# A change to a kernel

A Trainium2 kernel in raw Bass. Each change is traced through the code before it is run; then its result is given, and at the end why.

## The inputs

From the reference program:

~~~python
kernel_name = 'mk_gnn_preln_d4_gnn_r32_9c6296'
~~~

The reference program's inputs, by name, type and shape:

~~~text
x: float32 [3125, 128]
src: int32 [50000]
dst: int32 [50000]
edge_attr_16: float32 [50000, 16]
edge_attr_4: float32 [50000, 4]
edge_attr_8: float32 [50000, 8]
node_type_4: int32 [3125]
L1_gnn_W1: float32 [160, 128]
L1_gnn_b1: float32 [128]
L1_gnn_W2: float32 [128, 128]
L1_gnn_b2: float32 [128]
L2_gnn_W_l: float32 [128, 128]
L2_gnn_b_l: float32 [128]
L2_gnn_W_r: float32 [128, 128]
L2_gnn_b_r: float32 [128]
L2_gnn_att: float32 [4, 32]
L2_gnn_bias: float32 [128]
L3_gnn_W_up_s: float32 [32, 32]
L3_gnn_W_up_v: float32 [32, 32]
L3_gnn_W_r1: float32 [8, 8]
L3_gnn_W_r2: float32 [8, 128]
L3_gnn_W_dn_s: float32 [64, 64]
L3_gnn_W_dn_v: float32 [64, 32]
L3_gnn_W_sk_s: float32 [4, 32, 64]
L3_gnn_W_sk_v: float32 [4, 32, 32]
~~~

## The kernel

This version passes the check below. Parts that the changes do not touch are left out, as marked.

~~~python
from contextlib import ExitStack
import concourse.bass as bass
from concourse import mybir
F32 = mybir.dt.float32
BF16 = mybir.dt.bfloat16
I32 = mybir.dt.int32
F32R = mybir.dt.float32r
ALU = mybir.AluOpType
ACT = mybir.ActivationFunctionType
AX = mybir.AxisListType.X
P = 128
NODES, D = 3125, 128
# ... lines 13 to 15 left out
NT = -(-EDGES // P)
NV = NT + NBLK - 1
VB = 5
NB = NV // VB
# ... lines 20 to 25 left out
LAST = ((NB - 1) % DEPTH, (NB - 1) // DEPTH)
VG = -(-NV // P)
VW = VG * P
# ... lines 29 to 36 left out
FIRST = 5
# ... lines 38 to 46 left out
SUBS = NPAD // SUBW
# ... lines 48 to 51 left out
SBLK = -(-SLOTS // PER_BLK)
OBLK = SBLK - NBLK
NVA = NT + SUBS - 1
AV = 7
AB = -(-NVA // AV)
GA = -(-(NVA + 1) // P)
# ... lines 58 to 61 left out
RING = 3
# ... lines 63 to 66 left out
NSRC = 448
# ... lines 68 to 76 left out
assert GRP * NSRC >= NODES and all((s * 73 + 36) >> 11 == s * SUBW // NSRC for s in range(SUBS))
assert NB * VB == NV and (NB - PEEL) % DEPTH == 0 and AV <= BANKS - 1 and AB * AV < GA * P and SLOTS % 2 == 0 and NVA == NT + SUBS - 1 and SPAN * P <= 4096 and SUBS % PER_BLK == 0 and OBLK == 2 and OVER < P
def gnn_program(nc, x, edge_ids, last_dst, edge_attrs, species, w1a, w1b, b1, w2, row_params, wlr, wup,
                wr1, wr2, wdn_a, wdn_b, wsk, out):
    ctx = ExitStack()
    with ctx:
# ... lines 83 to 102 left out
        with nc.sbuf_tensor("ALL_R", [P, ALL_W], F32R) as ALL_R:
# ... lines 104 to 109 left out
        with nc.sbuf_tensor("HOT_R", [P, 2 * VB * NSRC], F32R) as HOT_R:
# ... lines 111 to 113 left out
        EI = place("EI", [P, 5, VW])
# ... lines 115 to 127 left out
        block_words = sb("block_words", [1, NB], I32)
# ... lines 129 to 132 left out
        iota_h = sb("iota_h", [P, NSRC + P], mybir.dt.int16)
# ... lines 134 to 160 left out
        def view(t, offset, dims, parts=P, dt=None):
            t, at = t if isinstance(t, tuple) else (t, 0)
            width = 1
            for n in t.shape[1:]:
                width *= n
            return bass.AP(t, offset + at, [[width, parts]] + [list(d) for d in dims])
        def adj(slot):
            return lambda c, m: exact((RX, slot * ABLK + c * m), [[1, m]])
        def first_adj(b):
            at = b % RING * P if b < NBLK else (RING + b - NBLK) * P
            return lambda c, m: exact((RX, c * WIDE + at), [[1, m]])
        H0 = view(HB, 0, [[HW, NBLK], [1, HW]])
        HIGH0_AT = 2 * VB * NSRC
# ... lines 174 to 184 left out
        def sel_tile(m):
            return EI, m % SEL_RING * P
        def exact(at, dims, parts=P):
            tensor, offset = at
            name = [n for n, u in (("HB", HB), ("RX", RX), ("SCR", SCR), ("AT", AT), ("EI", EI), ("G", G), ("begins", begins)) if u is tensor][0]
# ... lines 190 to 197 left out
        KS = view(OH, 0, [[NVA + 1, 2], [1, NVA + 1]])
        WORD_AT = RING * ABLK
# ... lines 200 to 206 left out
        WIDE = (RING * PER_BLK + OVER) * SUBW
        KEY_AT = 22 * (NV + 1)
        assert NBLK * WIDE <= SIZES["RX"][1] + NPAD + 1280 and ROWS * (NV + 1) - KEY_AT >= 16 * KEYS // 2
        assert all((m * 171 >> 12) == m // (RING * PER_BLK) for m in range(SUBS))
# ... lines 211 to 225 left out
        holds, used = [None] * RING, [-1] * RING
        for i in range(LAYERS):
            nodes = list(range(NBLK)) if i % 2 else list(range(NBLK - 1, -1, -1))
            for b in list(range(NBLK, SBLK)) + nodes:
                n = len(STEPS)
                fetch, last = 0, -1
                if n < FIRST:
                    STEPS.append((i, b, None, 0, -1))
                    continue
                if b not in holds:
                    r = min(range(RING), key=lambda q: used[q])
                    last, holds[r] = max(used[r], FIRST - 1), b
# ... lines 238 to 243 left out
        stored = lambda r: len(range(r, SBLK, RING))
        SPREAD = FULL - FIRST
        BATCH_OF = [list(range(NB * (n - FIRST) // SPREAD, NB * (n + 1 - FIRST) // SPREAD)) if FIRST <= n < FULL else [] for n in range(N_STEP)]
        assert sum(BATCH_OF, []) == list(range(NB))
# ... lines 248 to 258 left out
        assert 2 * NSRC + LA <= 1280
# ... lines 260 to 274 left out
        def fill_copy(f):
            g, j = FILLS[f]
            n = 1 if j == 1 else 4
            if j < 2:
                w = P
                dst = view(EI, 4 * j * VW + g * P, [[VW, n], [1, w]])
# ... lines 281 to 285 left out
        def hot_src(p, q):
            return HOT_R[:, (p * VB + q) * NSRC:(p * VB + q + 1) * NSRC]
# ... lines 288 to 376 left out
        assert SKIP_STEP * (NBLK + 1) < NB - DEPTH
# ... lines 378 to 384 left out
        def s(name):
            if name not in S:
                S[name] = sem(name)
            return S[name]
        block = ctx.enter_context(nc.Block())
        def batches(eng, body):
            for k in range(NB):
                body(k, k % DEPTH, k // DEPTH)
        uses = lambda p: (NB - 1 - p) // DEPTH + 1
# ... lines 394 to 410 left out
        def _(sp):
# ... lines 412 to 418 left out
            sp.dma_start(rowi[:, 2 * NT:2 * NT + VW], block_of_visit.rearrange("g v -> (g v)").rearrange("(o n) -> o n", o=1)).then_inc(s("blocks_in"), 16)
# ... lines 420 to 433 left out
            for b in range(SBLK):
                copied = sp.value_load(store_words[0:1, b:b + 1], min_val=PER_BLK // 2, max_val=SLOTS // 2) if b < NBLK else SLOTS // 2
                sp.wait_ge(s("pair_copied"), copied)
                at = b % RING * P if b < NBLK else (RING + b - NBLK) * P
                m = ROWS_OF[b]
                sp.dma_start(adjacency[b][:, 0:NBLK * m].rearrange("p (c n) -> p c n", c=NBLK), wide(at, m).bitcast(F32)).then_inc(s(f"block_moved{b % RING}"), 16)
            for r in range(RING):
                sp.wait_ge(s(f"block_moved{r}"), 16 * stored(r))
            sp.wait_ge(s("vectors_moved"), 16)
            for n, (i, b, slot, fetch, last) in enumerate(STEPS):
                if n == 2 * SBLK + RING + 1:
                    sp.wait_ge(s("block_updated"), 2 * NBLK)
                    sp.dma_start(view(AT, (SH + 1) * (NV + 1), [[1, 3 * (NV + 1)]]), vector_rows).then_inc(s("vectors_moved"), 16)
                if fetch:
                    sp.wait_ge(s("block_summed"), last + 1)
                    m = NBLK * ROWS_OF[b]
                    sp.dma_start(exact((RX, slot * ABLK), [[1, m]]).bitcast(F32), adjacency[b][:, 0:m]).then_inc(s(f"block_moved{slot}"), 16)
# ... lines 451 to 457 left out
            sp.wait_ge(s("attrs_summed"), NB)
            sp.dma_start(view(AT, SPECIES_AT + NPAD + SPECIES * OUTW, [[1, VW]], 1).bitcast(I32),
                         block_of_visit.rearrange("g v -> (g v)").rearrange("(o n) -> o n", o=1)).then_inc(s("blocks_in"), 16)
            for i in range(2):
                src = XL
                for c in range(CHUNKS):
                    sp.wait_ge(s("table_ready"), CHUNKS * i + c + 1)
                    sp.dma_start(tables[i][c * CB * P:(c + 1) * CB * P, :].rearrange("(b p) d -> p b d", p=P),
                                 src[:, c * CB:(c + 1) * CB]).then_inc(s("table_written"), 16)
                if i == 0:
                    sp.wait_ge(s("attrs_summed"), NB)
                    sp.dma_start(view(AT, SPECIES_AT, [[1, NPAD]]).bitcast(I32), species.partition_broadcast(P)).then_inc(s("species_loaded"), 16)
                    sp.dma_start(view(AT, SKIP_AT, [[1, SPECIES * OUTW]]), wsk).then_inc(s("species_loaded"), 16)
                    sp.dma_start(radial, radial_rows.rearrange("v (a e) -> (v a) e", e=P)[0:RG * P, :].rearrange("(g p) e -> p g e", p=P)).then_inc(s("radial_loaded"), 16)
                    sp.wait_ge(s("radial_zeroed"), 1)
                    for j in range(VPG):
                        sp.dma_start(wr1_s[8 * j:8 * j + 8, 8 * j:8 * j + 8], wr1.rearrange("(a q) c -> a q c", q=VB)[:, 0, 0:8]).then_inc(s("radial_loaded"), 16)
                    for k in range(NS + DEPTH):
                        if k < NS:
                            if k >= DEPTH:
                                sp.wait_ge(s("z_hot"), k - DEPTH + 1)
                            w = SIZE[k] * P
                            sp.dma_start(near(k % DEPTH)[:, 0:w], dst_in_block[k * SB * P:k * SB * P + w].partition_broadcast(P)).then_inc(s(f"near_in{k % DEPTH}"), 16)
                        if k >= DEPTH:
                            n = k - DEPTH
                            slot, w = n % ROWS_RING, SIZE[n] * D
                            sp.wait_ge(s(f"score_gathered{slot}"), 16 * SB * (n // ROWS_RING) + 16 * SIZE[n])
                            sp.dma_start(gathered_rows[:, n * SB * D:n * SB * D + w], score_rows(slot).rearrange("p a b -> p (a b)")[:, 0:w]).then_inc(s(f"rows_stored{slot}"), 16)
                            for j in sums_at(n + 2):
                                load_rows(j)
                        if k == SP_HIDDEN:
                            sp.wait_ge(s("radial_hidden_ready"), RG // 2)
                            sp.dma_start(radial_hidden.rearrange("(g p) e -> p g e", p=P), radial).then_inc(s("hidden_stored"), 16)
                    for k in range(NS + 2, N_STEPS):
                        for j in sums_at(k):
                            load_rows(j)
                    for i in range(ROWS_RING):
                        sp.wait_ge(s(f"rows_stored{i}"), 16 * len(range(i, NS, ROWS_RING)))
                    sp.wait_ge(s("hidden_stored"), 16)
                if i == 1:
                    def load_hidden(k, p, m):
                        if late(k, DEPTH):
                            sp.wait_ge(s("conv_weights_made"), k - DEPTH + 1)
                        sp.dma_start(bc(SCR, CH_AT + p * P, [[1, P]], 8 * VB),
                                     radial_hidden[bass.ds(k * 8 * VB, 8 * VB), :]).then_inc(s(f"hidden_back{p}"), 16)
                    batches(sp, load_hidden)
            for piece_no, (b0, b1) in enumerate(END_PARTS):
                b1 = min(b1, NBLK - 1)
                sp.wait_ge(s("result_ready"), piece_no + 1)
                sp.dma_start(out[b0 * P:b1 * P, :].rearrange("(b p) d -> p b d", p=P), X[:, b0:b1, :]).then_inc(s("out_written"), 16)
            sp.dma_start(out[(NBLK - 1) * P:NODES, :], X[0:NODES - (NBLK - 1) * P, NBLK - 1, :]).then_inc(s("out_written"), 16)
            sp.wait_ge(s("out_written"), 16 * (len(END_PARTS) + 1))
            sp.wait_ge(s("table_written"), written(2))
        @block.gpsimd
        def _(pool):
            pool.memset(X[:, NBLK - 1, :], 0.0).then_inc(s("constants_made"), 1)
            pool.iota(iota_i[:], pattern=[[1, P]], base=0, channel_multiplier=0).then_inc(s("constants_made"), 1)
            pool.iota(tvi[:], pattern=[[P, VG]], base=0, channel_multiplier=1).then_inc(s("constants_made"), 1)
            pool.iota(stvi[:], pattern=[[P, GA]], base=0, channel_multiplier=1).then_inc(s("constants_made"), 1)
            pool.iota(rowi[:, NT:2 * NT], pattern=[[1, NT]], base=0, channel_multiplier=0).then_inc(s("constants_made"), 1)
            pool.memset(ident[:], 0.0).then_inc(s("constants_made"), 1)
            pool.memset(ones_row[:], 1.0).then_inc(s("constants_made"), 1)
            pool.memset(AT[:, 16:17, :], 1.0).then_inc(s("constants_made"), 1)
            pool.iota(iota_h[:, 0:NSRC], pattern=[[1, NSRC]], base=1, channel_multiplier=0).then_inc(s("constants_made"), 1)
            pool.iota(iota_h[:, NSRC:NSRC + P], pattern=[[1, P]], base=0, channel_multiplier=0).then_inc(s("constants_made"), 1)
            pool.memset(zeros_b[:], 0.0).then_inc(s("constants_made"), 1)
            pool.wait_ge(s("constants_made"), 6)
            pool.affine_select(out=ident[:], in_=ident[:], compare_op=ALU.not_equal, fill=1.0, base=0,
                               pattern=[[-1, P]], channel_multiplier=1).then_inc(s("constants_made"), 1)
            pool.wait_ge(s("pairs_found"), 1)
            for g in range(GA):
                at = bass.IndirectOffsetOnAxis(ap=stvi[:, g:g + 1], axis=0)
                pool.indirect_dma_start(built_ids(g), None, edge_ids, at).then_inc(s("built_ids_in"), 16)
            pool.wait_ge(s("tiles_found"), 1)
            for g in range(VG):
                at = bass.IndirectOffsetOnAxis(ap=tvi[:, g:g + 1], axis=0)
                pool.indirect_dma_start(id_rows(g), None, edge_ids, at).then_inc(s("ids_in"), 16)
            for g in range(VG):
                at = bass.IndirectOffsetOnAxis(ap=tvi[:, g:g + 1], axis=0)
                if g >= 2:
                    pool.wait_ge(s("fill_turned"), 5 * (g - 1))
                    pool.wait_ge(s(f"radial_rows_stored{g % 2}"), 16 * (g // 2))
# ... lines 540 to 545 stand in the diff
                if k >= ROWS_RING:
                    pool.wait_ge(s("z_read"), k - ROWS_RING + 1)
                    pool.wait_ge(s(f"rows_stored{i}"), 16 * m)
                for q in range(SIZE[k]):
                    v = SB * k + q
                    pool.indirect_dma_start(score_rows(i)[:, q], None, tables[0],
                                            bass.IndirectOffsetOnAxis(ap=src_idx[:, v:v + 1], axis=0)).then_inc(s(f"score_gathered{i}"), 16)
            pool.wait_ge(s("species_loaded"), 32)
            pool.tensor_copy(view(AT, SPECIES_AT, [[1, NPAD]]), view(AT, SPECIES_AT, [[1, NPAD]]).bitcast(I32)).then_inc(s("species_ready"), 1)
            for i, name in ((1, "conv"),):
                pool.wait_ge(s("table_written"), written(i + 1))
                def gather(k, p, m):
                    if late(k, DEPTH):
                        pool.wait_ge(s("messages_ready"), k - DEPTH + 1)
                    for q in range(VB):
                        pool.indirect_dma_start(G[:, p, q, :], None, tables[i],
                                                bass.IndirectOffsetOnAxis(ap=src_idx[:, VB * k + q:VB * k + q + 1], axis=0)
                                                ).then_inc(s(f"{name}_gathered{p}"), 16)
                batches(pool, gather)
        @block.scalar
        def _(act):
            load_all(act)
            def deviation(n):
                act.wait_ge(s("var_ready"), n + 1)
                act.activation(small[:, 4, :], small[:, 3, :], ACT.Sqrt).then_inc(s("std_ready"), 1)
            def norm_part(n):
                to = H0[:, :, 0:D] if n == 0 else H
                if n:
                    deviation(n)
                act.wait_ge(s("norm_scales"), n + 1)
                for b in range(4 * ACT_GROUPS):
                    ins = act.activation(to[:, b, :], X[:, b, :], ACT.Relu, bias=small[:, 2, b:b + 1], scale=small[:, 5, b:b + 1])
                    if b % 4 == 3:
                        ins.then_inc(s("normed_act"), 1)
            def copy_fills(first, last):
                for f in range(first, last):
                    act.wait_ge(s("fill_turned"), f + 1)
                    dst, src = fill_copy(f)
                    act.copy(dst, src).then_inc(s("fill_copied_act"), 1)
            act.wait_ge(s("constants_made"), 11)
            copy_fills(0, KINDS_AT)
            for g in range(GA):
                w = min(P, NVA + 1 - g * P)
                act.wait_ge(s("keys_turned"), g + 1)
                act.copy(KS[:, :, g * P:g * P + w], PS[:, key_bank(g), 0:2 * P].rearrange("p (j v) -> p j v", j=2)[:, :, 0:w]).then_inc(s("keys_copied"), 1)
            copy_fills(KINDS_AT, LAST_ATTRS)
            deviation(0)
            copy_fills(LAST_ATTRS, N_FILL)
            act.wait_ge(s("fill_copied_act"), N_FILL)
            zeros2 = view(zeros_b, 0, [[0, 2], [1, KEYS]])
            for j in range(BANKS // 2):
                act.copy(banks(j), zeros2).then_inc(s("banks_zeroed"), 2)
            norm_part(0)
            def copy_means(g):
                w = min(4, NBLK - 4 * g) * P
                act.wait_ge(s("means_turned"), g + 1)
                act.copy(view(SCR, g * 512, [[1, w]], 32), PS[0:32, 4 + g % 2, 0:w]).then_inc(s("mt_ready"), 1)
            def copy_picked(g):
                act.wait_ge(s("mt_ready"), 7 + g)
                act.wait_ge(s("src_means_picked"), g + 2)
                act.copy(view(SCR, g * NSRC, [[1, NSRC]], 16), PS[0:16, 6 + g % 2, 0:NSRC]).then_inc(s("mt_ready"), 1)
            def dst_hot(k):
                p = k % 2
                if k >= 2:
                    act.wait_ge(s("attrs_summed"), k - 1)
                act.copy(attr_parts(p)[:, :, 0:16], view(AT, VB * k, [[1, VB], [NV + 1, 16]]))
                for q in range(VB):
                    ins = act.activation(OHD(p)[:, q], iota[:], ACT.Abs, bias=view(EI, 3 * VW + VB * k + q, [[1, 1]]), scale=-1.0)
                ins = act.activation(hot_src(p, VB - 1), iota_h[:, 0:NSRC], ACT.Abs, bias=view(EI, 2 * VW + VB * k + VB - 1, [[1, 1]]), scale=-1.0)
                ins.then_inc(s("dst_hot"), 1)
                act.wait_ge(s("dst_hot"), 2 * k + 1)
                act.activation(hot_src(p, VB - 1), hot_src(p, VB - 1), ACT.Relu, bias=1.0, scale=-1.0)
                act.activation(OHD(p), OHD(p), ACT.Relu, bias=1.0, scale=-1.0).then_inc(s("dst_hot"), 1)
            def copy_low(n):
                i, b = STEPS[n][0:2]
                w = HW if i == 0 else D
                act.wait_ge(s("block_summed"), n + 1)
# ... lines 623 to 625 left out
            def select_over(n):
                i, b = STEPS[n][0:2]
                u = n - OBLK * (i + 1)
                if u >= 2:
                    act.wait_ge(s("block_summed"), (u - 2) // NBLK * SBLK + OBLK + (u - 2) % NBLK + 1)
# ... lines 631 to 636 left out
            for j in range(SLOTS // 2):
                word = act.value_load(pair_words[0:1, j:j + 1], min_val=0, max_val=(RING * PER_BLK + OVER) << 16)
                act.wait_ge(s("visit_built"), (word & 1023) + 1)
                b = 2 * j // PER_BLK
                if 2 * j % PER_BLK == 0 and RING <= b < NBLK:
                    act.wait_ge(s(f"block_moved{b % RING}"), 16 * (b // RING))
# ... lines 643 to 650 left out
            for n in range(N_STEP):
                if n + 1 < N_STEP:
                    if STEPS[n + 1][1] < NBLK:
                        select_over(n + 1)
                    if n + 1 == FIRST:
                        for r in range(RING):
                            act.wait_ge(s(f"block_moved{r}"), 16 * stored(r))
                        act.wait_ge(s("block_summed"), FIRST)
# ... lines 659 to 674 left out
            def sum_one_hot(j):
# ... lines 676 to 679 left out
                for q in range(n):
                    ins = act.activation(hot[:, q], iota[:], ACT.Abs, bias=view(EI, 3 * VW + v + q, [[1, 1]]), scale=-1.0)
# ... lines 682 to 722 left out
            def weights_and_hot(k, p):
# ... lines 724 to 727 left out
                for q in range(VB):
                    ins = act.activation(OH[:, p, q, :], iota[:], ACT.Abs, bias=view(EI, 3 * VW + VB * k + q, [[1, 1]]), scale=-1.0)
# ... lines 730 to 738 left out
            weights_and_hot(NB - 1, LAST[0])
# ... lines 740 to 754 left out
        def _(dve):
# ... lines 756 to 815 left out
            dve.tensor_tensor(begun, view(jumps, 0, [[0, 2], [1, OVER]]), view(bv, 0, [[1, 2], [0, OVER]]), ALU.is_equal)
# ... lines 817 to 825 left out
            done(dve.scalar_tensor_tensor(turn, turn, -float(RING * PER_BLK), stv[:, 2, 0:2], ALU.mult, ALU.add))
            done(dve.tensor_tensor(stv[:, 3, 0:2], stv[:, 1, 0:2], turn, ALU.subtract))
            done(dve.tensor_scalar(stv[:, 3, 0:2], stv[:, 3, 0:2], float(RING * PER_BLK - 1), None, ALU.add))
# ... lines 829 to 846 left out
            dve.tensor_scalar(stv[:, 2, 0:2], stv[:, 2, 0:2], float(NVA), None, ALU.min).then_inc(s("merge_found"), 1)
# ... lines 848 to 890 left out
            for g in range(GA):
                dve.scalar_tensor_tensor(key_rows(g)[:, 0:P], view(HB, (2 * GA + g) * P, [[1, P]]), stv[:, 3, g:g + 1], view(HB, g * P, [[1, P]]),
                                         ALU.is_equal, ALU.mult).then_inc(s("keys_ready"), 1)
# ... lines 894 to 896 left out
            done(dve.tensor_copy(block_words[:], view(begins, B0, [[VB, NB]], 1).bitcast(I32)))
            for q in range(1, VB):
                done(dve.tensor_scalar(rowi[:, 0:NB], view(begins, B0 + q, [[VB, NB]], 1).bitcast(I32), 5 * q, None, ALU.logical_shift_left))
                done(dve.tensor_tensor(block_words[:], block_words[:], rowi[:, 0:NB], ALU.bitwise_or))
# ... lines 901 to 917 left out
            dve.tensor_scalar(st[2], vc, -float(NSRC), 1.0, ALU.mult, ALU.add)
            done(dve.scalar_tensor_tensor(vc, vb, -64.0, vc, ALU.mult, ALU.add))
            dve.tensor_tensor(st[2], st[2], st[0], ALU.add)
            dve.tensor_scalar(st[1], vc, 64.0, None, ALU.add)
            dve.tensor_scalar(invalid_neg[:], vb, 1.0, BIG, ALU.subtract, ALU.mult)
            done(dve.tensor_tensor(va, id_part(1), id_part(2), ALU.not_equal))
            dve.tensor_tensor(st[4], va, vb, ALU.mult).then_inc(s("kinds_ready"), 1)
            dve.wait_ge(s("kinds_ready"), 1)
            dve.wait_ge(s("x_loaded"), 32)
            norm(0)
            dve.wait_ge(s("fill_copied_act"), N_FILL)
            dve.tensor_copy(src_idx[:], EI[:, 0, 0:NV + 1]).then_inc(s("idx_made"), 1)
            dve.wait_ge(s("constants_made"), 8)
            def one_hot(dst, kind, k):
                return dve.tensor_tensor(dst, view(iota, 0, [[0, VB], [1, P]]), view(EI, kind * VW + VB * k, [[1, VB], [0, P]]), ALU.is_equal)
            dve.wait_ge(s("constants_made"), 10)
            dve.wait_ge(s("keys_copied"), GA)
            for i in range(2):
                dve.wait_ge(s(f"radial_rows_stored{i}"), 32)
            for v in range(NVA):
                if v >= HOTS:
                    dve.wait_ge(s("visit_built"), v - HOTS + 1)
                dve.tensor_scalar(src_hot(v), iota_h[:, NSRC:NSRC + P], KS[:, 1, v:v + 1], None, ALU.is_equal)
                dve.tensor_scalar(key_hot(v), iota_h[:, 0:KEYS], KS[:, 0, v:v + 1], None, ALU.is_equal).then_inc(s("visit_hot"), 1)
            dve.wait_ge(s("normed_act"), ACT_GROUPS)
            sixteenth, rest, over_rows = stv[:, 7, 0:2], stv[:, 5, 1:2], stv[:, 6, 0:2]
            over_sub = view(SCR, HIGH0_AT, [[1, OVER]])
            in_slot = view(SCR, HIGH0_AT + 16, [[OVER, 2], [1, OVER]])
            done(dve.tensor_tensor(over_sub, jumps[:], iota[:, 1:1 + OVER], ALU.subtract))
            done(dve.tensor_scalar(rest, stv[:, 5, 0:1], -float(SUBW), bv[:, 0:1], ALU.mult, ALU.add))
            done(dve.tensor_scalar(sixteenth, iota[:, 0:2], float(PER_BLK), stv[:, 5, 0:1], ALU.mult, ALU.add))
            done(dve.tensor_tensor(in_slot, view(iota, 0, [[0, 2], [1, OVER]]), per_part(7, 2, OVER), ALU.is_equal))
            done(dve.tensor_tensor(in_slot, in_slot, view(SCR, HIGH0_AT, [[0, 2], [1, OVER]]), ALU.mult))
            done(dve.tensor_reduce(over_rows, in_slot, AX, ALU.add))
            done(dve.tensor_scalar(over_rows, over_rows, float(SUBW), rest, ALU.mult, ALU.add))
            for j in range(OBLK):
                done(dve.tensor_scalar(node_of_row[:, j], iota[:, 0:NBLK], -float(P), over_rows[:, j:j + 1], ALU.mult, ALU.add))
            high0, low0 = exact((SCR, HIGH0_AT), [[D, NBLK], [1, D]]), exact((HB, 0), [[HW, NBLK], [1, D]])
            dve.memset(exact((SCR, HIGH0_AT + NBLK * D), [[1, 2]]).bitcast(F32), 0.0)
            dve.memset(exact((HB, D), [[HW, NBLK], [1, HW - D]]).bitcast(F32), 1.0)
            for j in range(OBLK):
                dve.memset(exact(over_sums(j), [[1, 2 * HW]]).bitcast(F32), 0.0)
            dve.tensor_copy(high0, H0[:, :, 0:D])
            done(dve.tensor_tensor(X[:], X[:], H0[:, :, 0:D], ALU.add))
            done(dve.tensor_tensor(low0, H0[:, :, 0:D], high0.bitcast(F32), ALU.subtract))
            dve.memset(small[:, 7, :], 0.0).then_inc(s("sage_ready"), 1)
            dve.wait_ge(s("pair_copied"), SLOTS // 2)
            dve.memset(PS[:, 2, :], 0.0)
            dve.memset(PS[:, 4:8, :], 0.0).then_inc(s("sums_zeroed"), 1)
            dve.wait_ge(s("visit_built"), NVA)
            def attr_batch(k):
                p = k % 2
                if k >= 2:
                    dve.wait_ge(s("attrs_summed"), k - 1)
                attrs = lambda n: view(AT, VB * k, [[1, VB], [NV + 1, n]])
                member = view(G, GROUP_AT, [[GRP, VB], [1, GRP], [0, SA]])
                part16 = lambda j: attr_parts(p)[:, :, j * 16:(j + 1) * 16]
                left = view(G, LEFT_AT, [[16, VB], [1, 16]])
                half = lambda at: view(G, at, [[SA, VB], [1, SA]])
                by_group = lambda at: view(G, at, [[SA, VB], [0, GRP], [1, SA]])
                into = lambda j: grouped(p, j).rearrange("p (v g a) -> p v g a", v=VB, g=GRP)
                def src_hot_of(q):
                    return dve.tensor_scalar(hot_src(p, q), iota_h[:, 0:NSRC], view(EI, 2 * VW + VB * k + q, [[1, 1]]), None, ALU.is_equal)
                dve.tensor_tensor(view(G, GROUP_AT, [[GRP, VB], [1, GRP]]), view(iota, 0, [[0, VB], [1, GRP]]),
                                  view(EI, VW + VB * k, [[1, VB], [0, GRP]]), ALU.is_equal)
                split = mark(dve.tensor_scalar(half(HIGH_AT).bitcast(I32), attrs(SA).bitcast(I32), 12, 12, ALU.logical_shift_right,
                                               ALU.logical_shift_left))
                src_hot_of(0)
                dve.wait_ge(s("dve_step"), split)
                split = mark(dve.tensor_tensor(half(LOW_AT), attrs(SA), half(HIGH_AT), ALU.subtract))
                dve.tensor_tensor(into(0), member, by_group(HIGH_AT), ALU.mult)
                dve.wait_ge(s("dst_hot"), 2 * k + 1)
                left_made = mark(dve.tensor_tensor(left, attrs(16), part16(0), ALU.subtract))
                src_hot_of(1)
                dve.wait_ge(s("dve_step"), left_made)
                left_made = mark(dve.tensor_copy(part16(1), left))
# ... lines 994 to 1001 stand in the diff
                i, b = STEPS[n][0:2]
                w = HW if i == 0 else D
                m = ROWS_OF[b]
                tensor, at = over_sums(b - NBLK)
                lower = low_sums[0:m, n % 2, :]
                dve.wait_ge(s("low_copied"), n + 1)
                if i == 0:
                    dve.tensor_copy(exact((tensor, at + D), [[1, HW - D]], m), lower[:, D:HW])
                dve.tensor_tensor(scratch[0:m], PS[0:m, n % 2, w:w + D], lower[:, 0:D], ALU.add).then_inc(s("sums_split"), 1)
                dve.wait_ge(s("sums_split"), n + 1)
                done(dve.tensor_copy(exact((tensor, at), [[1, D]], m), scratch[0:m]))
                dve.tensor_tensor(exact((tensor, at + w), [[1, D]], m), scratch[0:m], exact((tensor, at), [[1, D]], m).bitcast(F32),
                                  ALU.subtract).then_inc(s("over_split"), 1)
                dve.wait_ge(s("over_split"), OBLK * i + b - NBLK + 1)
            def update_node(n):
                i, b = STEPS[n][0:2]
                w = HW if i == 0 else D
                u = n - OBLK * (i + 1)
                p = i % 2
                lower = low_sums[:, n % 2, :]
                degree = inv_deg[:, 1, b:b + 1]
                dve.wait_ge(s("low_copied"), n + 1)
                if i == 0:
                    done(dve.tensor_scalar(small[:, 1, b:b + 1], lower[:, D:D + 1], 1.0, None, ALU.max))
                    dve.tensor_scalar(no_edges[:, b:b + 1], lower[:, D:D + 1], 0.5, None, ALU.is_lt)
                    done(dve.reciprocal(degree, small[:, 1, b:b + 1]))
                dve.tensor_tensor(scratch, PS[:, n % 2, w:w + D], lower[:, 0:D], ALU.add).then_inc(s("sums_split"), 1)
                dve.wait_ge(s("sums_split"), n + 1)
                done(dve.scalar_tensor_tensor(scratch, scratch, degree, part(high(p, b)), ALU.mult, ALU.add))
                done(dve.tensor_tensor(scratch, scratch, part(low(p, b)), ALU.add))
                if i < LAYERS - 1:
                    split = mark(dve.tensor_copy(exact(high(1 - p, b), [[1, D]]), scratch))
                added = dve.scalar_tensor_tensor(X[:, b, :], scratch, 1.0 / (1.0 + i), X[:, b, :], ALU.mult, ALU.add)
                if i < LAYERS - 1:
                    added = mark(added)
                    dve.wait_ge(s("dve_step"), split)
                    dve.tensor_tensor(exact(low(1 - p, b), [[1, D]]), scratch, part(high(1 - p, b)), ALU.subtract).then_inc(s("block_updated"), 1)
                    dve.wait_ge(s("dve_step"), added)
                else:
                    added.then_inc(s("block_updated"), 1)
                dve.wait_ge(s("block_updated"), u + 1)
                if i == LAYERS - 1:
                    done(dve.bn_stats(node_stats(1, b), X[:, b, :]))
            def attr_means():
                dve.wait_ge(s("attrs_summed"), NB)
                by_dst = view(PS, 4 * 512, [[DSLOT, NBLK], [16, 3], [1, 16]])
                dve.tensor_copy(view(SUMS, 0, [[1, NSRC]], LA), PS[0:LA, 2, 0:NSRC])
                done(dve.tensor_scalar(view(SUMS, NSRC, [[1, NSRC]], LA), PS[0:LA, 2, 0:NSRC], 1.0, None, ALU.max))
                done(dve.reciprocal(view(SUMS, NSRC, [[1, NSRC]], LA), view(SUMS, NSRC, [[1, NSRC]], LA)))
                dve.tensor_copy(view(SUMS, 2 * NSRC, [[SA, GRP], [1, SA]], LA), view(ident, SA - 1, [[SA, GRP], [0, SA]], LA)).then_inc(s("means_ready"), 1)
                done(dve.memset(means[:], 0.0))
                done(dve.tensor_copy(means[:, :, 16:32], by_dst[:, :, 0, :]))
                done(dve.tensor_tensor(means[:, :, 16:32], means[:, :, 16:32], by_dst[:, :, 1, :], ALU.add))
                done(dve.tensor_tensor(means[:, :, 16:32], means[:, :, 16:32], by_dst[:, :, 2, :], ALU.add))
                dve.tensor_tensor(means[:, :, 16:32], means[:, :, 16:32], view(inv_deg, NBLK, [[1, NBLK], [0, 16]]), ALU.mult).then_inc(s("means_ready"), 1)
            dve.wait_ge(s("vectors_moved"), 16)
            for n in range(N_STEP):
                if n + 1 < N_STEP:
                    if n + 1 == FIRST:
                        for r in range(RING):
                            dve.wait_ge(s(f"block_moved{r}"), 16 * stored(r))
                        dve.wait_ge(s("block_summed"), FIRST)
                    for k in BATCH_OF[n + 1]:
                        attr_batch(k)
                if STEPS[n][1] < NBLK:
                    update_node(n)
                else:
                    split_sums(n)
                if n == FULL:
                    attr_means()
                if n == FULL + 2:
                    dve.wait_ge(s("src_means_picked"), 1)
                    src_sums = view(SUMS, 0, [[1, NSRC]], LA)
                    dve.tensor_tensor(src_sums, src_sums, PS[0:LA, 2, 0:NSRC], ALU.mult).then_inc(s("means_ready"), 1)
            norm(1)
# ... lines 1077 to 1112 left out
            def hot_by_dst(k):
# ... lines 1114 to 1117 left out
                dve.tensor_scalar(view(OH, k % DEPTH * VB * P, [[1, w]]), near(k % DEPTH)[:, 0:w], tv[:, 0, 0:1], None, ALU.is_equal).then_inc(s("z_hot"), 1)
# ... lines 1119 to 1158 left out
            def join_ends():
# ... lines 1160 to 1165 left out
                for b in range(1, len(GROUPS)):
                    ins = dve.tensor_scalar(view(AT, KEEP_AT + b, [[1, 1]]), PS[:, 2, STARTS[b]:STARTS[b] + 1], tv[:, 0, 0:1], None, ALU.is_equal)
# ... lines 1168 to 1179 left out
            def pack_words():
# ... lines 1181 to 1183 left out
                shifted = view(AT, at + VW, [[1, NS]], 1).bitcast(I32)
# ... lines 1185 to 1246 left out
            def place_maxima(i):
# ... lines 1248 to 1259 left out
                dve.tensor_tensor(m, m, view(EI, 4 * VW + v0, [[1, n], [0, HEADS]]), ALU.mult).then_inc(s("maxima_placed"), 1)
# ... lines 1261 to 1341 left out
            def by_species(g):
                w = min(2, NBLK - 2 * g) * P
                for kind in range(SPECIES):
                    ins = dve.scalar_tensor_tensor(view(AT, HM_AT + (g % 2 * SPECIES + kind) * 2 * P, [[1, w]]),
                                                   view(AT, SPECIES_AT + g * 2 * P, [[1, w]]), float(kind),
                                                   view(HT, g * 2 * P, [[1, w]]), ALU.is_equal, ALU.mult)
# ... lines 1348 to 1366 left out
            def message(k, p, m):
# ... lines 1368 to 1395 left out
                if k + 1 < NB:
# ... lines 1397 to 1403 left out
            for q, at_adds in enumerate([where_to_add(NB - 1)] * VB):
                add_up(NB, q, *at_adds)
# ... lines 1406 to 1420 left out
                    done(ins)
                    dve.tensor_tensor(X[:, b0:b1, 0:32], X[:, b0:b1, 0:32], at(0, [[1, 32]]), ALU.add)
                    xv = view(X, b0 * D + 32, [[D, b1 - b0], [3, 32], [1, 3]])
                    dve.tensor_tensor(xv, xv, at(64, [[1, 32], [32, 3]]), ALU.add).then_inc(s("result_ready"), 1)
        @block.tensor
        def _(pe):
            def turn_h(n):
                for b in range(NBLK):
                    if b % 4 == 0:
                        if n == 0 and b >= 12:
                            pe.wait_ge(s("ht_ready"), b // 4 - 2)
                        if b < 4 * ACT_GROUPS:
                            pe.wait_ge(s("normed_act"), ACT_GROUPS * (n + 1) + b // 4 + 1)
                        elif b == 4 * ACT_GROUPS:
                            pe.wait_ge(s("normed_dve"), n + 2)
                    ins = pe.transpose(PS[:, turn_bank(n, b // 4), (b % 4) * P:(b % 4 + 1) * P], H[:, b, :], ident[:])
                    if b % 4 == 3 or b == NBLK - 1:
                        ins.then_inc(s("h_turned"), 1)
            pe.wait_ge(s("constants_made"), 8)
            pe.wait_ge(s("merge_ready"), 1)
            pe.matmul(PS[:, 2, 0:NT], ones_row[:], last_of_tile, start=True, stop=True)
            pe.matmul(PS[:, 3, 0:NT], ones_row[:], sub_of_tile, start=True, stop=True).then_inc(s("merge_spread"), 1)
            pe.wait_ge(s("ends_ready"), 1)
            pe.matmul(PS[:, 0, 0:NT], ones_row[:], rowf[:, 0:NT], start=True, stop=True).then_inc(s("ends_spread"), 1)
            pe.wait_ge(s("merge_found"), 1)
            pe.wait_ge(s("constants_made"), 12)
            for g in range(GA):
                row = PS[0:1, 3, g * P:(g + 1) * P] if g < 4 else PS[0:1, 1, 3 * P:4 * P]
                pe.matmul(row, stv[:, 4, g:g + 1], ident[:], start=True, stop=True)
            for g in range(2):
                ins = pe.matmul(PS[0:1, 1, (g + 1) * P:(g + 2) * P], stv[:, 2, g:g + 1], ident[:], start=True, stop=True)
                ins = pe.matmul(PS[0:1, 2, g * P:(g + 1) * P], stv[:, 6, g:g + 1], ident[:], start=True, stop=True)
            ins.then_inc(s("merge_turned"), 1)
            pe.wait_ge(s("blocks_ready"), 1)
            pe.transpose(PS[0:4, 1, 0:P], tv[:, 4, :], ident[:]).then_inc(s("blocks_in_psum"), 1)
            pe.wait_ge(s("blocks_turned"), 1)
            def turn_fills(first, last):
                for f in range(first, last):
                    g, j = FILLS[f]
                    if j == 2:
                        pe.wait_ge(s(f"attrs_in{g % 2}"), 16 * (g // 2 + 1))
                    if f == KINDS_AT:
                        pe.wait_ge(s("kinds_ready"), 1)
                        pe.wait_ge(s("keys_copied"), GA)
                    if nth(f) >= 4:
                        last = max(i for i in range(f) if fill_bank(i) == fill_bank(f))
                        pe.wait_ge(s("fill_copied_act"), last + 1)
                    n = 4 if j != 1 else 1
                    for i in range(n):
                        if j < 2:
                            src = view(RX, (5 * g + 4 * j + i) * P, [[1, P]])
                        else:
                            src = view(SCR, (g % 2) * N_ATTR * P + (4 * (j - 2) + i) * P, [[1, P]])
                        ins = pe.transpose(PS[:, fill_bank(f), i * P:(i + 1) * P], src, ident[:])
                    ins.then_inc(s("fill_turned"), 1)
            turn_fills(0, KINDS_AT)
            pe.wait_ge(s("words_made"), 1)
            for g in range(GA):
                pe.wait_ge(s("keys_ready"), g + 1)
                if g >= 4:
                    pe.wait_ge(s("keys_copied"), g - 3)
                for j in range(2):
                    ins = pe.transpose(PS[:, key_bank(g), j * P:(j + 1) * P], key_rows(g)[:, j * P:(j + 1) * P], ident[:])
                ins.then_inc(s("keys_turned"), 1)
            turn_fills(KINDS_AT, N_FILL)
            for k in range(AB):
                _, words = nc.values_load_multi_w_load_instructions(bank_words[0:1, k * BANK_W:(k + 1) * BANK_W], engines=[mybir.EngineType.PE], min_val=0, max_val=(BANKS - 1) * 512,
                                                                    skip_runtime_bounds_check_because="a masked and shifted bank number, or the count of a slot")
                pe.wait_ge(s("banks_zeroed"), words[AV] & 255)
                for q in range(min(AV, NVA - AV * k)):
                    v = AV * k + q
                    pe.wait_ge(s("visit_hot"), v + 1)
                    pe.matmul(PSF[:, bass.ds(words[q], KEYS)], src_hot(v), key_hot(v), start=False, stop=False,
                              skip_group_check=True).then_inc(s("visit_built"), 1)
            def attr_sums(k):
                p = k % 2
# ... lines 1497 to 1502 stand in the diff
                                  start=False, stop=False, skip_group_check=True)
                for q in range(VB):
                    b = (word >> (5 * q)) & 31
                    ins = pe.matmul(PSF[:, bass.ds(b * DSLOT + 4 * 512, 48)], OHD(p)[:, q], attr_parts(p)[:, q],
                                    start=False, stop=False, skip_group_check=True)
                ins.then_inc(s("attrs_summed"), 1)
            def turn_means(g):
                w = min(4, NBLK - 4 * g)
                if g >= 2:
                    pe.wait_ge(s("mt_ready"), g - 1)
                for b in range(w):
                    ins = pe.transpose(PS[0:32, 4 + g % 2, b * P:(b + 1) * P], means[:, 4 * g + b, :], ident[:])
                ins.then_inc(s("means_turned"), 1)
            def pick_means(g):
                if g == 0:
                    pe.wait_ge(s("means_ready"), 3)
                if g >= 2:
                    pe.wait_ge(s("mt_ready"), 7 + g - 1)
                pe.matmul(PS[0:16, 6 + g % 2, 0:NSRC], ident[0:LA, g * SA:g * SA + 16], view(SUMS, 0, [[1, NSRC]], LA),
                          start=True, stop=True).then_inc(s("src_means_picked"), 1)
            pe.wait_ge(s("pair_copied"), SLOTS // 2)
            pe.wait_ge(s("sage_ready"), 1)
            for n, (i, b, slot, fetch, last) in enumerate(STEPS):
                if fetch:
                    pe.wait_ge(s(f"block_moved{slot}"), 16 * (stored(slot) + fetch))
                if n >= 2:
                    pe.wait_ge(s("sums_split"), n - 1)
                w = HW if i == 0 else D
                m = ROWS_OF[b]
                node = b < NBLK
                order = range(NBLK - 1, -1, -1) if i % 2 else range(NBLK)
                for j, c in enumerate(order):
                    if i and n % SBLK == 0 and j in (0, NBLK - 2):
                        pe.wait_ge(s("block_updated"), NBLK * i - (2 if j == 0 else 0))
                    ins = pe.matmul(PS[0:m, n % 2, 0:2 * w], (adj(slot) if slot is not None else first_adj(b))(c, m), both(i % 2, c, w), start=j == 0, stop=j == NBLK - 1 and not node)
                if node:
                    u = n - OBLK * (i + 1)
                    pe.wait_ge(s("over_split"), OBLK * (i + 1))
                    pe.wait_ge(s("sel_made"), 2 * OBLK * (u + 1))
                    for j in range(OBLK):
                        ins = pe.matmul(PS[:, n % 2, 0:2 * w], exact(sel_tile(OBLK * u + j), [[1, P]]), exact(over_sums(j), [[1, 2 * w]]),
                                        start=False, stop=j == OBLK - 1)
                ins.then_inc(s("block_summed"), 1)
                if n == FIRST:
                    pe.wait_ge(s("sums_zeroed"), 1)
                for k in BATCH_OF[n]:
                    attr_sums(k)
                if n == FULL + 1:
                    pe.wait_ge(s("means_ready"), 1)
                    pe.matmul(PS[0:LA, 2, 0:NSRC], view(SUMS, 2 * NSRC, [[1, LA]], LA), view(SUMS, NSRC, [[1, NSRC]], LA),
                              start=True, stop=True).then_inc(s("src_means_picked"), 1)
                    pe.wait_ge(s("means_ready"), 2)
                for g in range(7):
                    if n == FULL + 1 + (g + 1) // 3:
                        turn_means(g)
                    if n == FULL + 4 + (g + 1) // 3:
                        pick_means(g)
            pe.wait_ge(s("mt_ready"), 7 + GRP)
            pe.wait_ge(s("weights_loaded"), W_ALL)
            def hidden_of_means(g):
                w = min(4, NBLK - 4 * g) * P
                pe.matmul(PS[:, 2 + g % 5, 0:w], w1b_s[:], view(SCR, g * 512, [[1, w]], 32), start=True, stop=False)
            for g in range(5):
                hidden_of_means(g)
            turn_h(0)
            for g in range(7):
                w = min(4, NBLK - 4 * g) * P
                if g >= 5:
                    pe.wait_ge(s("hidden_biased"), g - 4)
                    hidden_of_means(g)
                pe.wait_ge(s("ht_ready"), g + 1)
                pe.matmul(PS[:, 2 + g % 5, 0:w], w1a_s[:], HTF[:, g * 512:g * 512 + w], start=False, stop=True).then_inc(s("hidden_made"), 1)
            for g in range(7):
                w = min(4, NBLK - 4 * g)
                pe.wait_ge(s("hidden_ready"), g + 1)
                if g >= 2:
# ... lines 1579 to 1592 left out
            def spread_ends():
# ... lines 1594 to 1597 left out
                for i in range(2):
                    ins = pe.matmul(PS[:, 2 + i, 0:NV], ones_row[:], view(EI, (3 + i) * VW, [[1, NV]], 1), start=True, stop=True)
# ... lines 1600 to 1724 left out
            sums(NB - 2, before(*LAST)[0])
            sums(NB - 1, LAST[0])
# ... lines 1727 to 1795 left out
~~~

## The check

Each version is built for the chip and then run in the instruction-level simulator with its race detector on. The run must end, and the outputs must be finite and agree with the reference within bounds. A version can fail by a data race, a semaphore race, a deadlock, NaN or inf, wrong values, a read of memory that it has not written, or a refusal by the build. The simulator fills memory that was never written with NaN and refuses most reads of bytes that still belong to an earlier tile.

## Change 1, to the kernel above

~~~diff
--- before.py
+++ after.py
@@ -540,6 +540,11 @@
                 pool.indirect_dma_start(view(SCR, (g % 2) * N_ATTR * P, [[1, N_ATTR * P]]), None, edge_attrs, at).then_inc(s(f"attrs_in{g % 2}"), 16)
             pool.memset(wr1_s[:], 0.0).then_inc(s("radial_zeroed"), 1)
             pool.wait_ge(s("idx_made"), 1)
+            pool.wait_ge(s("visit_built"), NVA)
+            for k in range(NB):
+                if k >= 2:
+                    pool.wait_ge(s("attrs_summed"), k - 1)
+                pool.tensor_scalar(hot_src(k % 2, 3), iota_h[:, 0:NSRC], view(EI, 2 * VW + VB * k + 3, [[1, 1]]), None, ALU.is_equal).then_inc(s("src_hot_pool2"), 1)
             pool.wait_ge(s("table_written"), written(1))
             for k in range(NS):
                 i, m = k % ROWS_RING, k // ROWS_RING
@@ -994,8 +999,7 @@
                 dve.tensor_tensor(into(1), member, by_group(LOW_AT), ALU.mult)
                 dve.wait_ge(s("dve_step"), left_made)
                 left_made = mark(dve.tensor_tensor(left, left, part16(1), ALU.subtract))
-                for q in (2, 3):
-                    src_hot_of(q)
+                src_hot_of(2)
                 dve.wait_ge(s("dve_step"), left_made)
                 dve.tensor_copy(part16(2), left).then_inc(s("attrs_hot"), 1)
             def split_sums(n):
@@ -1497,6 +1501,7 @@
                 word = pe.value_load(block_words[0:1, k:k + 1])
                 pe.wait_ge(s("attrs_hot"), k + 1)
                 pe.wait_ge(s("dst_hot"), 2 * k + 2)
+                pe.wait_ge(s("src_hot_pool2"), k + 1)
                 for q in range(VB):
                     for j in range(PARTS_L):
                         pe.matmul(PS[0:LA, 2, 0:NSRC], grouped(p, j)[:, q * LA:(q + 1) * LA], hot_src(p, q),
~~~

### Trace

1. The diff in order.
   - Pool: a wait on `visit_built` for NVA, then NB trips writing `hot_src(k % 2, 3)` in HOT_R from `iota_h` and EI row 2. From k = 2 a trip waits on `attrs_summed`. Each trip adds one to the new `src_hot_pool2`.
   - Vector: of q = 2 and 3, `attr_batch` keeps only `src_hot_of(2)`.
   - PE: `attr_sums(k)` gains a wait for `src_hot_pool2 >= k + 1`.

2. Counts. Trip 0 raises the semaphore to 1 and PE batch 0 wants 1. Trip 10 gives 11 and batch 10 wants 11. Trip NB-1 gives NB, which the last batch wants. One engine increments it in order, so a semaphore race does not arise.

3. Slot reuse inside the loop. k = 0 writes slot 0 and k = 1 writes slot 1, both without a wait. k = 2 waits for `attrs_summed >= 1`, so batch 0's reads are done. The last trip waits for NB-2, covering batch NB-3 of the same parity. The steady state is closed.

4. Can the Pool now block something that the batches need? Its later work starts with the score gathers from `tables[0]`, and SP starts writing tables only after `attrs_summed >= NB`. Radial and id loads are issued before the new loop. No cycle is visible.

5. Operands. The output and both inputs are SBUF, and the Pool has no PSUM operand here. The per-partition scalar from EI was copied by Scalar; Vector waits `fill_copied_act >= N_FILL` before `idx_made`, which the Pool awaits. `iota_h` is the Pool's own early output: each Q7 core keeps its own partitions, and Scalar's `constants_made >= 11` wait precedes those fills as well. The inputs are written.

6. Is the destination free at the first trip? The old write sat in `attr_batch`. `BATCH_OF` is empty below step FIRST = 5, and just before the first batch Vector runs `if n + 1 == FIRST:` with waits for every `block_moved{r}` at `16 * stored(r)` and for `block_summed >= FIRST`. Scalar has the same pair. The Pool has only `visit_built >= NVA`, so the move dropped both guards for q = 3 of batches 0 and 1.

7. What do those guards protect? NBLK = 25 and NPAD = 3200. The assertion `(s * 73 + 36) >> 11 == s * SUBW // NSRC` fits SUBW = 16, hence PER_BLK = 8. `first_adj` places the overflow blocks at `(RING + b - NBLK) * P`, that is columns 384 and 512, so a row is 5 * 128 = 640 = WIDE. The initial adjacency takes 25 * 640 = 16000 words from the start of RX. The assertion `NBLK * WIDE <= SIZES["RX"][1] + NPAD + 1280` permits it to run past RX by 3200 + 1280 = 4480 words.

8. HOT_R has `2 * VB * NSRC` = 2 * 5 * 448 = 4480 words, the same number. `HIGH0_AT = 2 * VB * NSRC` is an offset into SCR, and Vector fills `high0` there before `sage_ready`, while the wide adjacency is being made or read. Leaving exactly 4480 words before `high0` fits HOT_R lying over the head of SCR, with the RX overrun ending at the same place. The allocation lines are left out, so the address equality is inferred from these sizes and guards.

9. Trips at that place. `hot_src(0, 3)` is words 1344 to 1791 and `hot_src(1, 3)` is words 3584 to 4031 of HOT_R. Once the last PE visit completes, Pool trips 0 and 1 may run. Scalar may still be copying the last pairs: `pair_copied` follows `visit_built`. SP must then store blocks from `wide(at, m)`, and PE steps 0 to 4 must read `first_adj(b)`. None of these is ordered before the Pool write: `visit_built >= NVA` is met before the final copies, the stores and the sums.

10. Could another wait close it? `idx_made` is earlier, and `attrs_summed` applies only from k = 2. PE's new wait protects its own read of the one-hot and not earlier adjacency reads. Nothing printed closes it. Data could also be overwritten, but the missing ordering is met first.

11. Removed Vector work: `attrs_hot` still follows q = 0, 1 and 2, and Scalar still makes q = 4. All five pieces have an awaited producer.

12. Weighing: counts, reuse and progress hold. The early Pool write against the wide adjacency is unordered on every schedule if the inferred overlay holds. The forecast is a data race; a pass remains possible only if the hidden layout keeps HOT_R clear of it.

Verdict before the run: it fails with a data race (chance of passing: 22 in 100).

### Result

The version read memory that it had not written, or went out of bounds.

~~~text
RuntimeError: Attempt to read data for sbuf tensor ALL_R (id: 7) accessed memory that's potentially conflicting with
  - HOT_R (line 110, 
~~~

## Trying a fix

Step 6 found this: the dropped guards let the Pool write HOT_R (allocated at line 110) while ALL_R (id 7) still serves wide adjacency readers. The message is cut after line 110. The Pool needs both guards before trip 0; later trips follow in order.

~~~diff
--- before.py
+++ after.py
@@ -542,4 +542,7 @@
             pool.wait_ge(s("idx_made"), 1)
             pool.wait_ge(s("visit_built"), NVA)
+            for r in range(RING):
+                pool.wait_ge(s(f"block_moved{r}"), 16 * stored(r))
+            pool.wait_ge(s("block_summed"), FIRST)
             for k in range(NB):
                 if k >= 2:
~~~

The Pool now starts after the adjacency stores and sums 0 to 4, as Scalar does. Later `block_moved` increments follow SP's wait for the same stored counts, so they should not race. The first five sums need nothing from the new Pool loop, so no cycle appears. The remaining risk is an overlay in left-out lines that only Vector's program order used to protect. Chance of passing: 85 in 100.

The patched version passed the check.

The pass confirms that the two added guards suffice in the simulator, though the patched version was not run on a chip. It does not show which read was refused, or that each wait is needed alone. The message shows that HOT_R shares bytes with ALL_R; which adjacency words those are rests on allocation lines that are left out. The patch cures the fault and keeps the Pool's loop; it gives up the early start of trips 0 and 1. The retained `visit_built` wait is now redundant, since PE's visits precede its sums.

## Why change 1 failed

The rule comes from the check: most reads through one tensor are refused where the bytes have already passed to another. So, on the bytes that the two share, every read of the old contents has to finish before the first write under the new name. In the passing kernel, piece 3 was written by Vector, whose program order put it behind `block_moved{r} >= 16 * stored(r)` and `block_summed >= FIRST`.

A chip would likely be harmed too: engines run independently and synchronize only through semaphores, so adjacency words could become one-hots before a store or sum reads them. The chip outcome was not run.

The trace in hindsight. Steps 6 and 9 reached the cause; step 10's claim that "the missing ordering is met first", carried into step 12, chose the wrong class. It assumed that the race detector would speak before the tensor-ownership check. `nc.sbuf_tensor("ALL_R", ...)` and `nc.sbuf_tensor("HOT_R", ...)` are separately named tensors. With a Pool write to HOT_R possible ahead of the old adjacency reads, the refusal deserved at least equal rank.

Step 7 also stated too much. `WIDE` is `(RING * PER_BLK + OVER) * SUBW`, or 384 + 16 * OVER with its own values. Starts at 384 and 512 do not prove 640, because the second overflow block can be partial through `ROWS_OF[b]`. The figures of 640 and 16000 words were therefore unproved. The 4480-word allowance and the HOT_R size do recount correctly.

To carry over. When a write into reused bytes moves to a different engine, carry over every wait that retired the old contents of those bytes, or a wait that implies it, including those outside the moved helper. If an old-name read can follow the new-name write, rank the tensor-ownership refusal alongside a data race.
